# A change to a kernel

A Trainium2 kernel in Tile for eight cores. Each change is traced through the code before it is run; then its result is given, and at the end why.

## The inputs

From the reference program:

~~~python
kernel_name = 'mk_recurrent_d1_jaxref_r8_b58ba0'
_drawn_inputs = setup_float32
def setup_float32(seed: int=0):
    np.random.seed(seed)
    _w = jnp.asarray
    def _L0_attn_setup():
        import jax, jax.numpy as jnp
        import numpy as np
        EMBED_DIM = 256
        NUM_HEADS = 32
        HEAD_DIM = EMBED_DIM // NUM_HEADS
        BATCH = 2
        SEQ_LEN = 256
        key = jax.random.key(0)
        ks = jax.random.split(key, 5)
        scale = 1.0 / np.sqrt(EMBED_DIM)
        x = jax.random.normal(ks[0], (BATCH, SEQ_LEN, EMBED_DIM), dtype=jnp.float32)
        Wq = jax.random.normal(ks[1], (EMBED_DIM, EMBED_DIM), dtype=jnp.float32) * scale
        Wk = jax.random.normal(ks[2], (EMBED_DIM, EMBED_DIM), dtype=jnp.float32) * scale
        Wv = jax.random.normal(ks[3], (EMBED_DIM, EMBED_DIM), dtype=jnp.float32) * scale
        Wo = jax.random.normal(ks[4], (EMBED_DIM, EMBED_DIM), dtype=jnp.float32) * scale
        return {'x': x, 'Wq': Wq, 'Wk': Wk, 'Wv': Wv, 'Wo': Wo}
    _L0_attn_in = _L0_attn_setup()
    def _L0_ffn_setup():
        import jax, jax.numpy as jnp
        import numpy as np
        N_GROUP = 8
        TOPK_GROUP = 3
        TOP_K = 6
        ROUTED_SCALE = 1.0
        key = jax.random.key(0)
        ks = jax.random.split(key, 8)
        B, S, H, I, E = (2, 256, 256, 128, 32)
        SI = 2 * I
        s = 0.02
        return {'hidden_states': jax.random.normal(ks[0], (B, S, H), jnp.float32), 'gate_weight': jax.random.normal(ks[1], (E, H), jnp.float32) * s, 'w1': jax.random.normal(ks[2], (E, I, H), jnp.float32) * s, 'w2': jax.random.normal(ks[3], (E, H, I), jnp.float32) * s, 'w3': jax.random.normal(ks[4], (E, I, H), jnp.float32) * s, 'sw1': jax.random.normal(ks[5], (SI, H), jnp.float32) * s, 'sw2': jax.random.normal(ks[6], (H, SI), jnp.float32) * s, 'sw3': jax.random.normal(ks[7], (SI, H), jnp.float32) * s}
    _L0_ffn_in = _L0_ffn_setup()
    _d = {'L0_attn_x': _L0_attn_in['x'], 'L0_attn_Wq': _L0_attn_in['Wq'], 'L0_attn_Wk': _L0_attn_in['Wk'], 'L0_attn_Wv': _L0_attn_in['Wv'], 'L0_attn_Wo': _L0_attn_in['Wo'], 'L0_ffn_gate_weight': _L0_ffn_in['gate_weight'], 'L0_ffn_w1': _L0_ffn_in['w1'], 'L0_ffn_w2': _L0_ffn_in['w2'], 'L0_ffn_w3': _L0_ffn_in['w3'], 'L0_ffn_sw1': _L0_ffn_in['sw1'], 'L0_ffn_sw2': _L0_ffn_in['sw2'], 'L0_ffn_sw3': _L0_ffn_in['sw3']}
    _x0 = _d['L0_attn_x']
    _d['L0_attn_x'] = jax.random.normal(jax.random.fold_in(jax.random.key(0), 1), (8, 512, 256), dtype=_x0.dtype)
    del _x0
    return _d
def setup_float32(seed=0):
    import zlib
    import numpy as np
    out = dict(_drawn_inputs(seed))
    spreads = {}
    factors = {'L0_attn_Wq': 7.196,
     'L0_attn_Wk': 7.267,
     'L0_attn_Wv': 7.167,
     'L0_attn_Wo': 7.189,
     'L0_ffn_gate_weight': 8.0,
     'L0_ffn_w1': 8.0,
     'L0_ffn_w2': 8.0,
     'L0_ffn_w3': 8.0,
     'L0_ffn_sw1': 7.606,
     'L0_ffn_sw2': 7.551,
     'L0_ffn_sw3': 7.53}
    for name, (base, spread) in spreads.items():
        noise = np.random.default_rng([zlib.crc32(name.encode()), seed]).standard_normal(out[name].shape)
        drawn = base * np.exp(spread * noise) if base else spread * noise
        out[name] = jnp.asarray(drawn.astype(out[name].dtype))
    for name, factor in factors.items():
        out[name] = (out[name] * factor).astype(out[name].dtype)
    return out
def setup_inputs():
    return {k: jnp.asarray(v).astype(jnp.bfloat16) for k, v in setup_float32(0).items()}
~~~

## The kernel

This version passes the check below.

~~~python
import numpy as np
import concourse.bass as bass
import concourse.tile as tile
from concourse import mybir
from concourse.libnrt import PhysicalAddress
from concourse.masks import make_identity, make_upper_triangular
from concourse.replica_groups import get_dma_mask_from_physical, logical_to_physical_core_id
BF = mybir.dt.bfloat16
F32 = mybir.dt.float32
F32R = mybir.dt.float32r
ALU = mybir.AluOpType
ACT = mybir.ActivationFunctionType
X = mybir.AxisListType.X
GROUPS = [list(range(8))]
ALL = ("core_a", "core_b", "hbm")
def input_shard_spec():
    return {
        "L0_attn_x": (ALL, None, None),
        "L0_ffn_sw1": (ALL, None),
        "L0_ffn_sw2": (ALL, None),
        "L0_ffn_sw3": (ALL, None),
        "L0_attn_Wv": (ALL, None),
    }
ENG = mybir.EngineType
NTANH = 3
NDIRECT = 3
CAP = 128
ND = 5
def kernel(tc: tile.TileContext, ins: dict, outs: list) -> None:
    nc = tc.nc
    with tc.manual_schedule(engines={ENG.PE, ENG.Activation, ENG.DVE, ENG.Pool, ENG.SP}):
        _body(tc, nc, ins, outs[0])
def _body(tc, nc, ins, out):
    from contextlib import ExitStack
    x_d = ins["L0_attn_x"]
    act = nc.scalar.activation
    ISC = float(1.0 / np.sqrt(8.0))
    V, P_, T = nc.vector, nc.gpsimd, nc.tensor
    with ExitStack() as st:
        sb = st.enter_context(tc.sbuf_pool(name="sb", bufs=1))
        wk = st.enter_context(tc.sbuf_pool(name="wk", bufs=3))
        dr = st.enter_context(tc.tile_pool(name="dr", bufs=1, space=bass.MemoryType.DRAM))
        ps_m = st.enter_context(tc.psum_pool(name="ps_m", bufs=1))
        ps_h = st.enter_context(tc.psum_pool(name="ps_h", bufs=2))
        ps_y = st.enter_context(tc.psum_pool(name="ps_y", bufs=1))
        def S(name, shape, dt=BF):
            return sb.tile(shape, dt, name=name)
        gw = S("gw", [32, 256])
        xb = S("xb", [128, 4, 256])
        w1n = S("w1n", [128, 4, 256])
        w3n = S("w3n", [128, 4, 256])
        w2n = S("w2n", [128, 4, 2, 128])
        wq, wkk, wo = [S(n, [128, 2, 256]) for n in ("wq", "wkk", "wo")]
        sw1, sw3, sw2, wv = [S(n, [32, 256]) for n in ("sw1", "sw3", "sw2", "wv")]
        ones = S("ones", [128, 128])
        ident = S("ident", [128, 128])
        identr = S("identr", [128, 128], F32R)
        zer = S("zer", [128, 256])
        scr = S("scr", [128, 1], F32)
        epst = S("epst", [128, 1], F32)
        wsend = S("wsend", [128, 4, 768])
        wt = S("wt", [128, 4, 8, 768])
        wall = [wt[:, c] for c in range(4)]
        wa0, wb0 = wt[:, 0, :, 0:512], wt[:, 0, :, 512:768]
        ssend = S("ssend", [128, 8, 32])
        sall = S("sall", [128, 8, 8, 32])
        shT = S("shT", [128, 8, 256])
        s_sb = S("s_sb", [128, 4, 256])
        pieces = [(0, 2), (2, 2)]
        o_sb = S("osb", [128, 4, 256])
        osb = [o_sb[:, j0 : j0 + n] for j0, n in pieces]
        oall = [S(f"oall{i}", [128, 7, n, 256]) for i, (j0, n) in enumerate(pieces)]
        pid = nc.sync.partition_id()
        ld = nc.sync.dma_start
        for j in (0, 2):
            nc.scalar.dma_start(out=xb[:, j : j + 2], in_=x_d[0, :, :].rearrange("(p j) e -> p j e", j=4)[:, j : j + 2])
        nc.scalar.dma_start(out=gw[:], in_=ins["L0_ffn_gate_weight"][:, :])
        w1v = ins["L0_ffn_w1"].rearrange("(c r) i h -> i r c h", r=8)[:, bass.ds(pid, 1)].rearrange("i r c h -> i (r c) h")
        w3v = ins["L0_ffn_w3"].rearrange("(c r) i h -> i r c h", r=8)[:, bass.ds(pid, 1)].rearrange("i r c h -> i (r c) h")
        w2v = ins["L0_ffn_w2"].rearrange("(c r) (k p) i -> p r c k i", r=8, p=128)[:, bass.ds(pid, 1)].rearrange("p r c k i -> p (r c) k i")
        def ldw(ld, a, b):
            ld(out=w1n[:, a:b], in_=w1v[:, a:b])
            ld(out=w3n[:, a:b], in_=w3v[:, a:b])
            for e in range(a, b):
                ld(out=w2n[:, e], in_=w2v[:, e])
        def ldk(t, key):
            ld(out=t[:], in_=ins[key].rearrange("(k p) f -> p k f", p=128))
        ldw(ld, 0, 1)
        ldw(ld, 1, 2)
        ldw(ld, 2, 3)
        for t, key in ((sw1, "L0_ffn_sw1"), (sw3, "L0_ffn_sw3"), (sw2, "L0_ffn_sw2"), (wv, "L0_attn_Wv")):
            ld(out=t[:], in_=ins[key][:, :])
        ldk(wkk, "L0_attn_Wk")
        ldk(wq, "L0_attn_Wq")
        cc = st.enter_context(tc.collective(
            replica_groups=GROUPS, shared_outs=[w[:] for w in [wt, sall] + oall], sems=16))
        V.memset(zer[:], 0.0)
        V.memset(scr[:], 1.0)
        V.memset(ones[:], 1.0)
        V.memset(epst[:], 1e-5)
        V.memset(oall[0][:], 0.0)
        act(out=scr[:], in_=scr[:], func=ACT.Sqrt)
        y_g = [(0,), (1,), (2, 3), (4,)]
        y_r = {}
        for gs in y_g:
            t = dr.tile([1 + 128 * len(gs), 256], BF, name=f"y_r{gs[0]}")
            ld(out=t[0:1, :], in_=zer[0:1, :])
            for i, g in enumerate(gs):
                y_r[g] = (t, 1 + 128 * i)
        make_identity(nc, ident[:])
        tri = S("tri", [128, 128])
        make_upper_triangular(nc, tri[:], diag=False)
        iota = S("iota", [128, 256, 2])
        iota1 = S("iota1", [128, 256])
        P_.iota(iota1[:], pattern=[[1, 256]], base=0, channel_multiplier=0, allow_small_or_imprecise_dtypes=True)
        P_.tensor_copy(out=iota[:], in_=iota1[:].unsqueeze(2).to_broadcast([128, 256, 2]))
        P_.tensor_copy(out=identr[:], in_=ident[:])
        slot = S("slot", [128, 1], F32)
        P_.iota(slot[:], pattern=[[0, 1]], base=0, channel_multiplier=1, allow_small_or_imprecise_dtypes=True)
        def warm(n, wps):
            for _ in range(n):
                T.matmul(wps[:], zer[:, 0:128], zer[:], start=True, stop=True)
        rr = [0]
        def hp(shape, dt, name):
            rr[0] += 1
            k = rr[0] % 3
            if k == 0:
                return mp(shape, dt, name)
            return ps_h.tile(shape, dt, name=name, tag=("h1", "h3")[k - 1])
        def cp(eng, o, i):
            if eng is nc.scalar:
                eng.copy(out=o, in_=i)
            else:
                eng.tensor_copy(out=o, in_=i)
        def transposes(blocks, dst, eng, name, alloc=None, shape=None):
            n = len(blocks)
            w = blocks[0].shape[0]
            p = (alloc or hp)([128, n, w], BF, name)
            for q, b in enumerate(blocks):
                T.transpose(p[:, q, :], b, ident[:w, :w])
            cp(eng, dst, p[:].rearrange("p (k j) t -> p k j t", j=shape[2]) if shape else p[:])
        mk = [0, 2]
        def mp(shape, dt, name):
            mk[0] += 1
            if mk[1] == 0:
                return ps_m.tile(shape, dt, name=name, tag="m1")
            if mk[1] == 3:
                return ps_m.tile(shape, dt, name=name, tag="m0") if mk[0] % 2 else ya(shape, dt, name)
            return ps_m.tile(shape, dt, name=name, tag=f"m{mk[0] % mk[1]}")
        def ya(shape, dt, name):
            return ps_y.tile(shape, dt, name=name, tag="ya")
        def yb(shape, dt, name):
            return ps_y.tile(shape, dt, name=name, tag="yb")
        pk = [1]
        def pp(shape, dt, name):
            pk[0] += 1
            return (yb if pk[0] % 2 else mp)(shape, dt, name)
        gT = S("gT", [128, 2, 32])
        xrT = S("xrT", [128, 2, 512])
        def e_xrT(jp):
            transposes([xb[:, j, k * 128 : (k + 1) * 128] for k in range(2) for j in (jp, jp + 1)],
                       xrT[:, :, jp * 128 : jp * 128 + 256].rearrange("p k (j t) -> p k j t", j=2), nc.scalar, f"xrp{jp}",
                       shape=[128, 2, 2, 128])
        e_xrT(0)
        transposes([gw[:, q * 128 : (q + 1) * 128] for q in range(2)], gT[:], nc.scalar, "gTp")
        e_xrT(2)
        st6 = S("st6", [128, 4, 6], F32)
        mv = S("mv", [128, 4, 2], F32)
        for j in range(4):
            V.bn_stats(out=st6[:, j, :], in_=xb[:, j, :])
        for j in range(4):
            V.bn_aggr(out=mv[:, j, :], in_=st6[:, j, :])
        rstd = S("rstd", [128, 4], F32)
        std = S("std", [128, 4], F32)
        act(out=std[:], in_=mv[:, :, 1], func=ACT.Sqrt, bias=epst[:])
        def wblocks(c):
            b = [w1n[:, c, k * 128 : (k + 1) * 128] for k in range(2)]
            b += [w3n[:, c, k * 128 : (k + 1) * 128] for k in range(2)]
            return b + [w2n[:, c, k, :] for k in range(2)]
        def weights(c, eng, alloc=None, q0=0):
            transposes(wblocks(c)[q0:], wsend[:, c, q0 * 128 :].rearrange("p (q i) -> p q i", i=128), eng, f"wp{c}", alloc)
        winc = [None] * 6
        def wsendout(c):
            d, src = {0: (wa0, wsend[:, 0, 0:512]), 4: (wb0, wsend[:, 0, 512:768]),
                      5: (sall[:].rearrange("p r q i -> p r (q i)"), ssend[:].rearrange("p q i -> p (q i)"))}.get(
                          c) or (wall[c], wsend[:, c, :])
            winc[c] = cc.remote_dma_broadcast_einops(d, src, remote_sem=cc.sems[c], repeat="R p f -> S p R f")
        def wwait(c):
            dst = {0: wa0, 4: wb0, 5: sall[:]}[c] if c in (0, 4, 5) else wall[c]
            cc.wait_inc(cc.sems[c], winc[c], acquire=[dst])
            if c == 5:
                for a, b in ((0, 4), (6, 8)):
                    P_.tensor_copy(out=shT[:, a:b].rearrange("p q (r i) -> p q r i", r=8),
                                   in_=sall[:, :, a:b].rearrange("p r q i -> p q r i"))
        xc = S("xc", [128, 3, 256], F32)
        P_.tensor_tensor(out=xc[:], in0=xb[:, 1:4, :], in1=mv[:, 1:4, 0:1].to_broadcast([128, 3, 256]),
                         op=ALU.subtract)
        b0 = wblocks(0)
        wp0a = hp([128, 4, 128], BF, "wp0a")
        for q in range(4):
            T.transpose(wp0a[:, q, :], b0[q], ident[:])
        gs_ps = yb([128, 1, 32], F32, "gs_ps")
        for k in range(2):
            T.matmul(gs_ps[:, 0, :], ones[:], gT[:, k, :], start=(k == 0), stop=(k == 1))
        mg = S("mg", [128, 4, 32], F32)
        V.tensor_tensor(out=mg[:], in0=gs_ps[:].to_broadcast([128, 4, 32]),
                        in1=mv[:, :, 0:1].to_broadcast([128, 4, 32]), op=ALU.mult)
        cp(nc.scalar, wsend[:, 0, 0:512].rearrange("p (q i) -> p q i", q=4), wp0a[:])
        lg_ps = hp([128, 4, 32], F32, "lg_ps")
        for j in range(4):
            for k in range(2):
                T.matmul(lg_ps[:, j, :], xrT[:, k, j * 128 : (j + 1) * 128], gT[:, k, :],
                         start=(k == 0), stop=(k == 1))
        transposes(b0[4:], wsend[:, 0, 512:768].rearrange("p (q i) -> p q i", q=2), nc.scalar, "wp0b")
        act(out=scr[:], in_=scr[:], func=ACT.Exp)
        wsendout(0)
        wsendout(4)
        w1_ps = ya([128, 4, 128], BF, "w1_ps")
        for q, b in enumerate(wblocks(1)[:4]):
            T.transpose(w1_ps[:, q, :], b, ident[:])
        wps2 = yb([128, 256], F32, "wps2")
        warm(1, wps2)
        w2_ps = ps_m.tile([128, 8, 128], BF, name="w2_ps", tag="m0")
        for q, b in enumerate(wblocks(1)[4:]):
            T.transpose(w2_ps[:, 6 + q, :], b, ident[:])
        def w2_blocks(a, b):
            for q in range(a, b):
                T.transpose(w2_ps[:, q, :], wblocks(2)[q], ident[:])
        w2_blocks(0, 2)
        xnb = S("xnb", [128, 4, 256])
        def e_xnb(j):
            V.tensor_scalar(out=xnb[:, j, :], in0=xb[:, j, :], scalar1=mv[:, j, 0:1], scalar2=rstd[:, j : j + 1],
                            op0=ALU.subtract, op1=ALU.mult)
        nmr = S("nmr", [128, 1], F32)
        L = S("L", [128, 4, 32], F32)
        V.tensor_tensor(out=L[:], in0=lg_ps[:], in1=mg[:], op=ALU.subtract)
        V.reciprocal(out=rstd[:], in_=std[:])
        xnr = S("xnr", [128, 4, 256], F32R)
        xnT = S("xnT", [128, 2, 512])
        P_.tensor_tensor(out=xnr[:, 1:4, :], in0=xc[:], in1=rstd[:, 1:4].unsqueeze(2).to_broadcast([128, 3, 256]),
                         op=ALU.mult)
        wq32 = S("wq32", [128, 2, 256], F32R)
        wk32 = S("wk32", [128, 2, 256], F32R)
        gm = S("gm", [128, 4, 8], F32)
        V.tensor_reduce(out=gm[:].rearrange("p j g -> p (j g)"),
                        in_=L[:].rearrange("p j (g q) -> p (j g) q", q=4), axis=X, op=ALU.max)
        V.scalar_tensor_tensor(out=nmr[:], in0=mv[:, 1, 0:1], scalar=-1.0, in1=rstd[:, 1:2], op0=ALU.mult, op1=ALU.mult)
        act(out=xnb[:, 1, :], in_=xb[:, 1, :], func=ACT.Identity, bias=nmr[:], scale=rstd[:, 1:2])
        g8 = S("g8", [128, 4, 8], F32)
        for j in range(4):
            V.max(out=g8[:, j, :], in_=gm[:, j, :])
        ex = S("ex", [128, 4, 32], F32)
        msk = S("msk", [128, 4, 8])
        V.tensor_tensor(out=msk[:], in0=gm[:], in1=g8[:, :, 2:3].to_broadcast([128, 4, 8]), op=ALU.is_ge)
        nb = S("nb", [128, 4], F32)
        V.scalar_tensor_tensor(out=nb[:], in0=g8[:, :, 0], scalar=-1.0, in1=rstd[:], op0=ALU.mult, op1=ALU.mult)
        zz = S("zz", [128, 4], F32)
        rank_ps = ps_m.tile([128, 4, 8], F32, name="rank_ps", tag="m1")
        T.matmul(rank_ps[:].rearrange("p j g -> p (j g)"), tri[:], msk[:].rearrange("p j g -> p (j g)"),
                 start=True, stop=False, skip_group_check=True)
        for j in (1, 3):
            T.matmul(rank_ps[:, j, :], ones[:], msk[:, j - 1, :], start=False, stop=True, skip_group_check=True)
        w2_blocks(2, 4)
        warm(1, wps2)
        w2_blocks(4, 6)
        def e_ex(j):
            act(out=ex[:, j, :], in_=L[:, j, :], func=ACT.Exp, bias=nb[:, j : j + 1], scale=rstd[:, j : j + 1],
                accum_out=zz[:, j : j + 1])
        for j in range(2):
            e_ex(j)
        cp(nc.scalar, wsend[:, 1, 0:512].rearrange("p (q i) -> p q i", q=4), w1_ps[:])
        ind = S("ind", [128, 4, 8], F32)
        V.tensor_tensor(out=ind[:], in0=gm[:], in1=g8[:, :, 2:3].to_broadcast([128, 4, 8]), op=ALU.is_lt)
        e_xnb(0)
        posb = S("posb", [128, 2, 8, 2])
        for h in range(2):
            V.scalar_tensor_tensor(out=posb[:, h].rearrange("p g j -> p j g"), in0=ind[:, 2 * h : 2 * h + 2, :],
                                   scalar=1000.0, in1=rank_ps[:, 2 * h : 2 * h + 2, :], op0=ALU.mult, op1=ALU.add)
        Gt = S("Gt", [128, 2, 8, 128, 2])
        Sg = S("Sg", [128, 2, 8, 2, 128])
        pos_d = dr.tile([2, 16, 128], BF, name="pos_d")
        posT = S("posT", [32, 128])
        def e_pos():
            ps = ps_m.tile([32, 128], BF, name="pos_ps", tag="m1")
            T.transpose(ps[:], posb[:].rearrange("p h g j -> p (h g j)"), ident[:])
            V.tensor_copy(out=posT[:], in_=ps[:])
            ld(out=pos_d[:].rearrange("h r t -> (h r) t"), in_=posT[:])
        def pos_all(half, g0=0, g1=8, ld=ld):
            ld(out=Sg[:, half, g0:g1].rearrange("p g j t -> p (g j) t"),
               in_=pos_d[half, 2 * g0 : 2 * g1].partition_broadcast(128))
        def e_Sg(half, g0, g1, eng=V):
            v = Sg[:, half, g0:g1].rearrange("p g j t -> p (g j t)")
            eng.tensor_scalar(out=v, in0=v, scalar1=slot[:, 0:1], scalar2=None, op0=ALU.is_equal)
        def onehots(half, g0, g1):
            V.tensor_tensor(out=Gt[:, half, g0:g1],
                            in0=iota[:, 0:128, :].unsqueeze(1).to_broadcast([128, g1 - g0, 128, 2]),
                            in1=posb[:, half, g0:g1, :].unsqueeze(2).to_broadcast([128, g1 - g0, 128, 2]),
                            op=ALU.is_equal)
        onehots(0, 0, 2)
        ml = S("ml", [128, 4, 32], F32)
        V.scalar_tensor_tensor(
            out=ml[:].rearrange("p j (g q) -> p (j g) q", q=4),
            in0=ind[:].rearrange("p j g -> p (j g)").unsqueeze(2).to_broadcast([128, 32, 4]),
            scalar=-1e30, in1=L[:].rearrange("p j (g q) -> p (j g) q", q=4), op0=ALU.mult, op1=ALU.add)
        e_pos()
        V.tensor_scalar(out=xnr[:, 0, :], in0=xb[:, 0, :], scalar1=mv[:, 0, 0:1], scalar2=rstd[:, 0:1],
                        op0=ALU.subtract, op1=ALU.mult)
        m8 = S("m8", [128, 4, 8], F32)
        for j in range(4):
            V.max(out=m8[:, j, :], in_=ml[:, j, :])
        xg = S("xg", [128, 16, 2, 128])
        csl = S("csl", [128, 2, 32])
        ixb = S("ixb", [128, 8])
        ixu = S("ixu", [128, 8], mybir.dt.uint32)
        def xr(g):
            return w3n[:, g - 2, :] if g < 6 else w1n[:, g - 6, :]
        x_r = dr.tile([256, 256], BF, name="x_r")
        csl1 = S("csl1", [128, 4])
        dg = {i: S(f"dg{i}", [128, 4, 128]) for i in (1, 2)}
        cT = S("cT", [32, 2, 128])
        ce_d = dr.tile([2, 32, 128], BF, name="ce_d")
        cebc = S("cebc", [128, 64, 128])
        def gather(ps, half, onehot_of):
            for k in range(2):
                for jj in range(2):
                    T.matmul(ps[:, k, :], xnb[:, half * 2 + jj, k * 128 : (k + 1) * 128], onehot_of(jj),
                             start=(jj == 0), stop=(jj == 1))
        def prep_x(half, gs, eng=None, alloc=None):
            n = len(gs)
            ps = (alloc or pp)([128, n, 2, 128], F32, "xg_ps")
            for i, g in enumerate(gs):
                gather(ps[:, i], half, lambda jj: Gt[:, half, g, :, jj])
            cp(eng or nc.scalar, xg[:, half * 8 + gs[0] : half * 8 + gs[0] + n], ps[:])
        prep_x(0, [0, 1], nc.scalar, hp)
        e_ex(2)
        e_ex(3)
        sel = S("sel", [128, 4, 32], F32)
        ss = S("ss", [128, 4], F32)
        den = S("den", [128, 4], F32)
        comb = S("comb", [128, 4, 8, 5])
        def e_sel(j):
            V.scalar_tensor_tensor(out=sel[:, j, :], in0=ml[:, j, :], scalar=m8[:, j, 5:6], in1=ex[:, j, :],
                                   op0=ALU.is_ge, op1=ALU.mult, accum_out=ss[:, j : j + 1])
        def e_den(js):
            V.scalar_tensor_tensor(out=den[:, js], in0=zz[:, js], scalar=1e-20, in1=ss[:, js], op0=ALU.mult, op1=ALU.add)
        def e_recip(js):
            V.reciprocal(out=den[:, js], in_=den[:, js])
        def e_comb(js):
            for j in range(js.start, js.stop):
                V.tensor_scalar(out=comb[:, j, :, 0:4], in0=sel[:, j, :].rearrange("p (g q) -> p g q", q=4),
                                scalar1=den[:, j : j + 1], scalar2=None, op0=ALU.mult)
        first, second = slice(0, 2), slice(2, 4)
        e_sel(0)
        e_sel(1)
        e_den(first)
        onehots(1, 0, 2)
        e_recip(first)
        e_comb(first)
        e_sel(2)
        e_sel(3)
        e_den(second)
        P_.tensor_copy(out=xnb[:, 2:4, :], in_=xnr[:, 2:4, :])
        G = S("G", [128, 2, 256], F32R)
        def e_ce(half, eng, alloc=mp):
            tiles = [(half, g) for g in range(8)] + ([(1, 0)] if half == 0 else [])
            n = len(tiles)
            ps = alloc([128, n, 5], F32, "csl_ps")
            for i, (hf, g) in enumerate(tiles):
                for jj in range(2):
                    T.matmul(ps[:, i, :], Gt[:, hf, g, :, jj], comb[:, hf * 2 + jj, g, :],
                             start=(jj == 0), stop=(jj == 1))
            cp(eng, csl[:].rearrange("p h c -> p (h c)")[:, half * 32 : half * 32 + 4 * n].rearrange("p (g q) -> p g q", q=4),
               ps[:, :, 0:4])
            if half:
                cp(eng, ixb[:], ps[:, :, 4])
            if half == 0:
                diag(dg[2], csl[:, 1, 0:4])
        def e_tok():
            for j in range(4):
                P_.iota(comb[:, j, :, 4], pattern=[[0, 8]], base=128 * (j % 2), channel_multiplier=1,
                        allow_small_or_imprecise_dtypes=True)
        def rows_out():
            ld(out=x_r[:].rearrange("(j p) e -> p j e", p=128), in_=xnb[:, 2:4])
        def rows_in(gs):
            P_.tensor_copy(out=ixu[:, gs[0] : gs[-1] + 1], in_=ixb[:, gs[0] : gs[-1] + 1])
            for g in gs:
                P_.indirect_dma_start(out=xr(g), out_offset=None, in_=x_r[:],
                                      in_offset=bass.IndirectOffsetOnAxis(ap=ixu[:, g : g + 1], axis=0))
        def prep_r(gs, alloc=None):
            n = len(gs)
            ps = (alloc or pp)([128, n, 2, 128], BF, "xr_ps")
            for i, g in enumerate(gs):
                for k in range(2):
                    T.transpose(ps[:, i, k, :], xr(g)[:, k * 128 : (k + 1) * 128], ident[:])
            cp(nc.scalar, xg[:, 8 + gs[0] : 8 + gs[0] + n], ps[:])
        def diag(dst, c):
            P_.tensor_tensor(out=dst[:], in0=ident[:].unsqueeze(1).to_broadcast([128, 4, 128]),
                             in1=c.unsqueeze(2).to_broadcast([128, 4, 128]), op=ALU.mult)
        def e_c(g):
            ps = ya([128, 4], F32, "c_ps")
            for jj in range(2):
                T.matmul(ps[:], Gt[:, 0, g, :, jj], comb[:, jj, g, 0:4], start=(jj == 0), stop=(jj == 1))
            cp(V, csl1[:], ps[:])
            diag(dg[1], csl1[:])
        def e_ceT(half, eng, alloc=mp):
            ps = alloc([32, 128], BF, "cT_ps")
            T.transpose(ps[:], csl[:, half], ident[:])
            cp(eng, cT[:, half], ps[:])
            ld(out=ce_d[half], in_=cT[:, half])
            for lo, hi in ((4, 16),) if half else ((8, 12), (12, 16)):
                ld(out=cebc[:, half * 32 + lo : half * 32 + hi, :], in_=ce_d[half, lo:hi, :].partition_broadcast(128))
            if half:
                pos_all(1, 0, 4)
        def e_ce4():
            ld(out=cebc[:, 24:32, :], in_=ce_d[0, 24:32, :].partition_broadcast(128))
            pos_all(0, 6, 8)
        def e_ce3():
            nc.scalar.dma_start(out=cebc[:, 48:56, :], in_=ce_d[1, 16:24, :].partition_broadcast(128))
        def e_ce5():
            pos_all(1, 4, 8, nc.scalar.dma_start)
            nc.scalar.dma_start(out=cebc[:, 56:64, :], in_=ce_d[1, 24:32, :].partition_broadcast(128))
        def e_ce2():
            nc.scalar.dma_start(out=wo[:], in_=ins["L0_attn_Wo"].rearrange("(k p) f -> p k f", p=128))
            nc.scalar.dma_start(out=cebc[:, 16:24, :], in_=ce_d[0, 16:24, :].partition_broadcast(128))
            pos_all(0, 5, 6, nc.scalar.dma_start)
        def e_gate():
            P_.tensor_copy(out=gate[:], in_=zrow[:, 0:1])
            wsendout(2)
        def e_w2():
            cp(V, wsend[:, 2, :].rearrange("p (q i) -> p q i", q=6), w2_ps[:, 0:6])
            mk[0], mk[1] = 1, 2
        def e_w1():
            cp(nc.scalar, wsend[:, 1, 512:768].rearrange("p (q i) -> p q i", q=2), w2_ps[:, 6:8])
            wsendout(1)
            e_tok()
            P_.tensor_copy(out=wk32[:], in_=wkk[:])
            P_.tensor_copy(out=wq32[:], in_=wq[:])
        def e_xnT():
            ps = mp([128, 2, 4, 128], BF, "xnT_ps")
            for k in range(2):
                for j in range(4):
                    T.transpose(ps[:, k, j, :], xnb[:, j, k * 128 : (k + 1) * 128], ident[:])
            cp(V, xnT[:].rearrange("p k (j t) -> p k j t", j=4), ps[:])
        G_ps = yb([128, 2, 256], F32, "G_ps")
        for eb in range(2):
            for n, j in enumerate((1, 2, 3, 0)):
                T.matmul(G_ps[:, eb, :], xnr[:, j, eb * 128 : (eb + 1) * 128], xnr[:, j, :],
                         start=(n == 0), stop=(n == 3))
        M = S("M", [128, 2, 256], F32R)
        ldw(ld, 3, 4)
        A = S("A", [128, 2, 256])
        smax = S("smax", [128, 2], F32)
        gate = S("gate", [128, 1], F32)
        zrow = S("zrow", [128, 2], F32)
        att = {}
        def e_ssend():
            ps = ya([128, 8, 32], BF, "ssp")
            for q in range(8):
                src = (sw1, sw3, sw2, wv)[q // 2]
                T.transpose(ps[:, q, :], src[:, (q % 2) * 128 : (q % 2 + 1) * 128], ident[:32, :32])
            cp(nc.scalar, ssend[:], ps[:])
            wsendout(5)
        def e_M():
            M_ps = yb([128, 2, 256], F32, "M_ps")
            for eb in range(2):
                for k in range(2):
                    T.matmul(M_ps[:, eb, :], G[:, k, eb * 128 : (eb + 1) * 128], wk32[:, k, :],
                             start=(k == 0), stop=(k == 1))
            e_ceT(0, nc.scalar)
            cp(nc.scalar, M[:], M_ps[:])
        def e_S():
            S_ps = yb([128, 2, 256], F32, "S_ps")
            for eb in range(2):
                for k in range(2):
                    T.matmul(S_ps[:, eb, :], wq32[:, k, eb * 128 : (eb + 1) * 128], M[:, k, :],
                             start=(k == 0), stop=(k == 1))
            V.tensor_reduce(out=smax[:], in_=S_ps[:], axis=X, op=ALU.max)
            V.tensor_scalar(out=smax[:], in0=smax[:], scalar1=-ISC, scalar2=None, op0=ALU.mult)
            att["S"] = S_ps
        def e_exp():
            S_ps = att["S"]
            for eb in range(2):
                act(out=A[:, eb, :], in_=S_ps[:, eb, :], func=ACT.Exp, bias=smax[:, eb : eb + 1], scale=ISC,
                    accum_out=zrow[:, eb : eb + 1])
        SH = -1
        def units(g):
            if g == SH:
                return [([shT[:, k, q * 128 : (q + 1) * 128] for k in range(2)],
                         [shT[:, 2 + k, q * 128 : (q + 1) * 128] for k in range(2)],
                         sall[:, :, 4 + q, :]) for q in range(2)]
            r = []
            for q in range(4):
                w = wt[:, g // 2, g % 2 * 4 + q, :]
                r.append(([w[:, k * 128 : (k + 1) * 128] for k in range(2)],
                          [w[:, 256 + k * 128 : 256 + (k + 1) * 128] for k in range(2)], w[:, 512:768]))
            return r
        def weigh(ps, g, half, onehot_of):
            for q in range(4):
                for jj in range(2):
                    j = half * 2 + jj
                    T.matmul(ps[:, q, :], comb[:, j, g, q : q + 1].to_broadcast([128, 128]),
                             onehot_of(jj), start=(jj == 0), stop=(jj == 1))
        def hidden(g, rhs, nk, cbc_of, tanh=False, mid=(), keep=False, pre=(), btw=()):
            us = units(g)
            nu = len(us)
            h1 = ps_h.tile([128, nu, nk], F32, name="h1", tag="h1")
            h3 = ps_h.tile([128, nu, nk], F32, name="h3", tag="h3")
            for q, (a, b, _) in enumerate(us):
                for k in range(2):
                    T.matmul(h1[:, q, :], a[k], rhs[k], start=(k == 0), stop=(k == 1))
            for q, (a, b, _) in enumerate(us):
                if q == 2:
                    for f in btw:
                        f()
                for k in range(2):
                    T.matmul(h3[:, q, :], b[k], rhs[k], start=(k == 0), stop=(k == 1))
            gt = wk.tile([128, nu, nk], BF, name="g", tag="g")
            h = hsb if keep else wk.tile([128, nu, nk], BF, name="h", tag="h")
            if tanh:
                th = wk.tile([128, nu, nk], F32, name="th", tag="th")
                act(out=th[:], in_=h1[:], func=ACT.Tanh, scale=0.5)
                V.scalar_tensor_tensor(out=gt[:], in0=th[:], scalar=1.0, in1=h1[:], op0=ALU.add, op1=ALU.mult)
            else:
                act(out=gt[:], in_=h1[:], func=ACT.Silu)
            for f in pre:
                f()
            cbc = cbc_of()
            for f in mid:
                f()
            if cbc is None:
                V.tensor_tensor(out=h[:], in0=h3[:], in1=gt[:], op=ALU.mult)
                return h, lambda: None
            u = wk.tile([128, nu, nk], BF, name="u", tag="u")
            V.tensor_tensor(out=u[:], in0=h3[:], in1=cbc, op=ALU.mult)
            return h, lambda: V.tensor_tensor(out=h[:], in0=u[:], in1=gt[:], op=ALU.mult)
        ys, yt = [None, None], [None]
        steps = ([(0, 0), (1, 0), (0, 1), (2, 0), (3, 0), (SH, 0), (SH, 1)] + [(g, 0) for g in range(4, 8)]
                 + [(g, 1) for g in range(1, 8)])
        hsb = S("hsb", [128, 2, 256])
        def front(i):
            g, half = steps[i]
            if g == SH:
                return hidden(g, [xnT[:, k, half * 256 : half * 256 + 256] for k in range(2)], 256, lambda: None, keep=half == 1)
            def cbc_of():
                if i < NDIRECT:
                    ps = mp([128, 4, 128], F32, "cb_ps")
                    if i:
                        for q in range(4):
                            T.matmul(ps[:, q, :], ones[:], dg[i][:, q, :], start=True, stop=True)
                    else:
                        weigh(ps, g, half, lambda jj: Gt[:, half, g, :, jj])
                    cb = wk.tile([128, 4, 128], BF, name="cb", tag="cb")
                    act(out=cb[:], in_=ps[:], func=ACT.Copy, scale=0.5 if i < NTANH else 1.0)
                    return cb[:]
                r0 = (half * 8 + g) * 4
                return cebc[:, r0 : r0 + 4, :]
            return hidden(g, [xg[:, half * 8 + g, k, :] for k in range(2)], 128, cbc_of, tanh=i < NTANH,
                          mid=mids.get(i, []), pre=pres.get(i, []), btw=[lambda: e_c(1), lambda: onehots(0, 2, 4), lambda: e_recip(second)] if i == 0 else [])
        ygb = [S(f"ygb{g}", [128, 256]) for g in range(8)]
        y_base = S("y_base", [128, ND, 2], F32)
        y_ok = S("y_ok", [128, ND, 2], F32)
        y_idx = S("y_idx", [128, ND, 2], mybir.dt.uint32)
        def y0b(g):
            return w1n[:, g - 1] if g in (3, 4) else w2n[:, min(g, 3)].rearrange("p k i -> p (k i)")
        def y_index():
            pos = posb[:, 0, 0:ND, :]
            P_.iota(y_base[:], pattern=[[0, ND], [0, 2]], base=1, channel_multiplier=0, allow_small_or_imprecise_dtypes=True)
            P_.memset(y_base[:, 3], float(y_r[3][1]))
            P_.tensor_tensor(out=y_base[:], in0=y_base[:], in1=pos, op=ALU.add)
            P_.tensor_scalar(out=y_ok[:], in0=pos, scalar1=127.5, scalar2=None, op0=ALU.is_lt)
            P_.tensor_tensor(out=y_base[:], in0=y_base[:], in1=y_ok[:], op=ALU.mult)
            P_.tensor_copy(out=y_idx[:], in_=y_base[:])
        def y_out(gs, ld=ld):
            for g in gs:
                ld(out=y_r[g][0][y_r[g][1] : y_r[g][1] + 128, :], in_=y0b(g))
        def y_tok(g):
            return cebc[:, 4 * g : 4 * g + 4, :].rearrange("p (j a) t -> p j (a t)", j=2)
        def y_in(gs):
            for g in gs:
                for jj in range(2):
                    P_.indirect_dma_start(out=y_tok(g)[:, jj, :], out_offset=None, in_=y_r[g][0][:],
                                          in_offset=bass.IndirectOffsetOnAxis(ap=y_idx[:, g, jj : jj + 1], axis=0))
        def y_add(eng, g):
            y = wk.tile([128, 2, 256], F32, name="ysum", tag="th")
            eng.tensor_tensor(out=y[:], in0=y_tok(0) if g == 1 else att["y"][:], in1=y_tok(g), op=ALU.add)
            att["y"] = y
        def reduce(g, half, h, alloc):
            yg_ps = alloc([128, 256], F32, "yg_ps")
            us = units(g)
            for q in range(4):
                T.matmul(yg_ps[:], h[:, q, :], us[q][2], start=(q == 0), stop=(q == 3))
            if half == 0 and g < ND:
                cp(nc.scalar, y0b(g), yg_ps[:])
                return None
            yg = ygb[g] if half else wk.tile([128, 256], BF, name="yg", tag="yg")
            cp(nc.scalar, yg[:], yg_ps[:])
            return yg
        def scatter(half, yg, slots, jjs=(0, 1)):
            first = ys[half] is None
            if first and half:
                mk[1] = 1
                b = ps_m.tile([128, 256], F32, name="yl", tag="m1")
                ys[1] = [yb([128, 256], F32, "y")[:], b[:]]
                V.memset(b[:], 0.0)
            for jj in jjs:
                T.matmul(ys[half][jj], slots(jj), yg, start=first and jj == 0, stop=False,
                         skip_group_check=True)
        def back(i, h):
            g, half = steps[i]
            if g != SH:
                yg = reduce(g, half, h, mp)
                if (half == 0 and g >= ND) or (half and g >= 1):
                    pend_s.append((i, yg))
                return
            if half == 0:
                shared(half, h)
        def shared(half, h, jjs=(0, 1)):
            us = units(SH)
            first = ys[half] is None
            if first:
                y = ya([128, 2, 256], F32, "y")
                ys[0] = [y[:, 0, :], y[:, 1, :]]
                yt[0] = y
            for jj in jjs:
                for q in range(2):
                    T.matmul(ys[half][jj], h[:, q, jj * 128 : (jj + 1) * 128], us[q][2],
                             start=first and jj == 0 and q == 0, stop=False,
                             skip_group_check=True)
        def pop_s():
            i, yg = pend_s.pop(0)
            g, half = steps[i]
            do_scatter(g, half, yg, (0,) if half else (0, 1))
            if half:
                pend_j.append((g, yg))
        def pop_j(n):
            for _ in range(n):
                g, yg = pend_j.pop(0)
                do_scatter(g, 1, yg, (1,))
        def do_scatter(g, half, yg, jjs=(0, 1)):
            scatter(half, yg[:], lambda jj: Sg[:, half, g, jj, :], jjs)
        I32 = mybir.dt.int32
        ov = S("ov", [128, 8, 2, 2], F32)
        ovm = S("ovm", [128, 9], F32)
        ovb = S("ovb", [128, 9])
        flag = S("flag", [1, 9], I32)
        def e_over():
            for h in range(2):
                V.scalar_tensor_tensor(out=ov[:, :, h].rearrange("p g j -> p j g"), in0=ind[:, 2 * h : 2 * h + 2, :],
                                       scalar=-2000.0, in1=posb[:, h].rearrange("p g j -> p j g"),
                                       op0=ALU.mult, op1=ALU.add)
            V.tensor_reduce(out=ovm[:, 0:8], in_=ov[:].rearrange("p g h j -> p g (h j)"), axis=X, op=ALU.max)
            V.tensor_reduce(out=ovm[:, 8:9], in_=ovm[:, 0:8], axis=X, op=ALU.max)
            V.tensor_scalar(out=ovb[:], in0=ovm[:], scalar1=127.5, scalar2=None, op0=ALU.is_ge)
        def e_flag():
            ps = yb([1, 9], F32, "flag_ps")
            T.matmul(ps[:], ones[:, 0:1], ovb[:], start=True, stop=True)
            V.tensor_copy(out=flag[:], in_=ps[:])
        def e_load():
            att["flag"] = load_flag(flag[0:1, 8:9])
        def load_flag(f):
            return nc.values_load(f, engines=[ENG.PE, ENG.Activation, ENG.DVE, ENG.Pool, ENG.SP], min_val=0, max_val=128)
        G1, x1, s1 = [S(n, [128, 2, 128]) for n in ("G1", "x1", "s1")]
        gt1, u1, hh1 = [S(n, [128, 4, 128]) for n in ("gt1", "u1", "hh1")]
        yg1 = S("yg1", [128, 256])
        pos1 = S("pos1", [128, 2, 2], F32)
        comb1 = S("comb1", [128, 4, 4])
        c1 = S("c1", [128, 4], F32)
        def e_hint():
            tc.mark_branch_hint_location("rest", engines=[ENG.PE, ENG.Activation, ENG.DVE, ENG.Pool, ENG.SP])
        def e_rest():
            h1 = ps_h.tile([128, 4, 128], F32, name="h1", tag="h1")
            h3 = ps_h.tile([128, 4, 128], F32, name="h3", tag="h3")
            pm = mp([128, 4, 128], F32, "rest_ps")
            for t in (h1, h3, pm):
                V.tensor_copy(out=t[:, 0, 0:1], in_=zer[:, 0:1])
            pflat = pm[:, 0:2, :].rearrange("p a f -> p (a f)")
            with tc.If(att["flag"] > 0, label="rest"):
                with tc.For_i(0, 8) as g:
                    here = load_flag(flag[0:1, bass.ds(g, 1)])
                    with tc.If(here > 0):
                        V.tensor_copy(out=wsend[:], in_=wt[:].rearrange("p c (k q) f -> p (c k) q f", q=4)
                                      [:, bass.ds(g, 1)].rearrange("p o q f -> p (o q) f"))
                        V.tensor_copy(out=pos1[:], in_=posb[:, :, bass.ds(g, 1), :].rearrange("p h o j -> p h (o j)"))
                        V.tensor_copy(out=comb1[:], in_=comb[:, :, bass.ds(g, 1), 0:4].rearrange("p j o q -> p j (o q)"))
                        for half in range(2):
                            for jj in range(2):
                                V.tensor_scalar(out=G1[:, jj, :], in0=iota[:, 128:256, 0], scalar1=pos1[:, half, jj : jj + 1],
                                                scalar2=None, op0=ALU.is_equal)
                            gather(pm[:, 0:2, :], half, lambda jj: G1[:, jj, :])
                            for jj in range(2):
                                T.matmul(pm[:, 2 + jj, :], G1[:, jj, :], ident[:], start=True, stop=True)
                            cp(nc.scalar, x1[:], pm[:, 0:2, :])
                            cp(nc.scalar, s1[:], pm[:, 2:4, :])
                            for jj in range(2):
                                T.matmul(pm[:, 0, 0:4], G1[:, jj, :], comb1[:, half * 2 + jj, :], start=(jj == 0), stop=(jj == 1))
                            cp(nc.scalar, c1[:], pm[:, 0, 0:4])
                            for k in range(2):
                                T.matmul(h1[:], x1[:, k, :], wsend[:, :, k * 128 : (k + 1) * 128], start=(k == 0), stop=(k == 1))
                            for k in range(2):
                                T.matmul(h3[:], x1[:, k, :], wsend[:, :, 256 + k * 128 : 256 + (k + 1) * 128],
                                         start=(k == 0), stop=(k == 1))
                            act(out=gt1[:], in_=h1[:], func=ACT.Silu)
                            V.tensor_tensor(out=u1[:], in0=h3[:], in1=c1[:].unsqueeze(2).to_broadcast([128, 4, 128]), op=ALU.mult)
                            V.tensor_tensor(out=u1[:], in0=u1[:], in1=gt1[:], op=ALU.mult)
                            for q in range(4):
                                T.matmul(pm[:, q, :], u1[:, q, :], ident[:], start=True, stop=True)
                            cp(nc.scalar, hh1[:], pm[:])
                            for q in range(4):
                                T.matmul(pflat, hh1[:, q, :], wsend[:, q, 512:768], start=(q == 0), stop=(q == 3))
                            cp(nc.scalar, yg1[:], pflat)
                            scatter(half, yg1[:], lambda jj: s1[:, jj, :])
        def finish_sum():
            ysum = wk.tile([128, 2, 256], F32, name="ysum", tag="th")
            gl = wk.tile([128, 2, 256], BF, name="gl", tag="gl")
            V.tensor_tensor(out=ysum[:], in0=att["y"][:], in1=yt[0][:], op=ALU.add)
            att["gl"], att["y"] = gl, ysum
        def finish_act():
            act(out=att["gl"][:], in_=att["y"][:], func=ACT.Silu)
        def finish_z():
            att["z"] = wk.tile([128, 2, 256], BF, name="z", tag="z")
            V.tensor_tensor(out=att["z"][:], in0=att["gl"][:], in1=s_sb[:, 0:2, :], op=ALU.mult)
        def finish(half):
            j0, nt = pieces[half]
            gl = att["gl"] if half == 0 else wk.tile([128, nt, 256], BF, name="gl", tag="gl")
            z = att["z"] if half == 0 else wk.tile([128, nt, 256], BF, name="z", tag="z")
            if half == 0:
                V.tensor_tensor(out=osb[0], in0=z[:], in1=xb[:, 0:2, :], op=ALU.add)
            else:
                cols = [slice(0, 128), slice(128, 256)]
                for jj in range(2):
                    for c in cols:
                        act(out=gl[:, jj, c], in_=ys[1][jj][:, c], func=ACT.Silu)
                    for c in cols:
                        V.tensor_tensor(out=z[:, jj, c], in0=gl[:, jj, c], in1=s_sb[:, 2 + jj, c], op=ALU.mult)
                    for c in cols:
                        V.tensor_tensor(out=osb[1][:, jj, c], in0=z[:, jj, c], in1=xb[:, 2 + jj, c], op=ALU.add)
            if half == 0:
                send_to_first(0, [(6, oall[0][:], osb[0])])
            else:
                send_to_first(1, [(7 + jj, oall[1][:, :, jj], osb[1][:, jj]) for jj in range(2)])
        def route(core, target):
            p, q = logical_to_physical_core_id(core), logical_to_physical_core_id(target)
            return get_dma_mask_from_physical(p, q), PhysicalAddress.from_phys(q)
        def send_to_first(half, parts):
            for arm in tc.SwitchCoreId([ENG.Pool], n=128):
                rank = arm.logical % 8
                first = arm.logical - rank
                mask, to = route(arm.logical, first)
                if rank != 0:
                    if half == 1:
                        P_.memset(oall[1][:], 0.0)
                    for sem, dst, src in parts:
                        cc.remote_dma(dst[:, rank - 1], src, remote_sem=cc.sems[sem],
                                      pid=to.pnc, routing_id=arm.pa.rid, dma_engine_mask=mask)
                else:
                    for sem, dst, src in parts:
                        inc = sum(bin(route(first + r, first)[0]).count("1") for r in range(1, 8))
                        cc.wait_inc(cc.sems[sem], inc, acquire=[dst])
        wos = S("wos", [128, 2, 256])
        P = S("P", [128, 2, 256])
        Rt = S("Rt", [128, 2, 256])
        def e_wos():
            V.reciprocal(out=zrow[:], in_=zrow[:])
            for eb in range(2):
                V.tensor_scalar(out=wos[:, eb, :], in0=wo[:, eb, :], scalar1=zrow[:, eb : eb + 1],
                                scalar2=None, op0=ALU.mult)
        def e_P():
            P_ps = yb([128, 2, 256], F32, "P_ps")
            for fb in range(2):
                for k in range(2):
                    T.matmul(P_ps[:, fb, :], A[:, k, fb * 128 : (fb + 1) * 128], wos[:, k, :],
                             start=(k == 0), stop=(k == 1))
            cp(nc.scalar, P[:], P_ps[:])
        def e_R():
            R_ps = mp([128, 2, 256], F32, "R_ps")
            for eb in range(2):
                for k in range(2):
                    T.matmul(R_ps[:, eb, :], shT[:, 6 + k, eb * 128 : (eb + 1) * 128], P[:, k, :], start=(k == 0), stop=(k == 1))
            cp(nc.scalar, Rt[:], R_ps[:])
        def e_s(js):
            n = len(js)
            s_ps = mp([128, n, 256], F32, "s_ps")
            for i, j in enumerate(js):
                for k in range(2):
                    T.matmul(s_ps[:, i, :], xnT[:, k, j * 128 : (j + 1) * 128], Rt[:, k, :],
                             start=(k == 0), stop=(k == 1))
            cp(nc.scalar, s_sb[:, js[0] : js[0] + n, :], s_ps[:])
        def send(c, eng, alloc=mp):
            weights(c, eng, alloc)
            wsendout(c)
        wwait(0)
        wwait(4)
        mids = {0: [lambda: cp(nc.scalar, G[:], G_ps[:])], 2: [e_S]}
        pres = {0: [e_w1]}
        hooks = {
            1: [lambda: prep_x(0, [2, 3], alloc=ya), lambda: prep_x(1, [0, 1], alloc=yb)],
            2: [lambda: wwait(5)],
            3: [e_xnT, e_ce2],
            4: [lambda: prep_x(0, [4, 5], alloc=yb), lambda: send(3, nc.scalar), lambda: y_out([1]), rows_out, lambda: y_in([1])],
            5: [lambda: y_out([2]), e_ce4, e_wos, lambda: wwait(2), e_over],
            6: [lambda: y_out([3]), lambda: e_ce(1, V), e_P, lambda: rows_in(range(2, 8)), lambda: y_in([2, 3])],
            7: [lambda: e_ceT(1, V), lambda: prep_x(0, [6, 7]), lambda: wwait(3)],
            8: [e_flag, e_R],
            9: [lambda: e_s([0, 1]), e_load, lambda: y_out([4], nc.scalar.dma_start), lambda: y_in([4])],
            10: [e_hint, lambda: prep_r([2, 3])],
            11: [lambda: prep_r([4, 5])],
            13: [e_ce5],
            14: [finish_z],
            15: [lambda: e_s([2])],
        }
        ends = {1: [lambda: y_out([0]), lambda: e_ce(0, nc.scalar, ya), e_M, e_w2, e_ssend, lambda: wwait(1)], 2: [e_exp, e_gate, y_index, lambda: y_in([0])],
                13: [finish_act], 14: [lambda: prep_r([6, 7], alloc=mp)]}
        late = {
            0: [lambda: onehots(0, 4, 8), lambda: e_comb(second)],
            3: [lambda: onehots(1, 2, 8)],
            6: [lambda: e_Sg(0, 5, 6)],
            9: [lambda: e_Sg(0, 6, 8)],
            10: [lambda: y_add(V, 1)],
            11: [lambda: e_Sg(1, 0, 4), lambda: y_add(V, 2), lambda: y_add(P_, 3), lambda: y_add(P_, 4)],
            12: [e_ce3],
            13: [lambda: finish_sum()],
            14: [lambda: e_Sg(1, 4, 6), lambda: finish(0), lambda: e_Sg(1, 6, 8, P_)],
        }
        mk[1] = 0
        pend_b, pend_s, pend_j = [], [], []
        for i in range(len(steps)):
            h, product = front(i)
            if i == 14:
                mk[0], mk[1] = 0, 3
            for f in hooks.get(i, []):
                f()
            product()
            for f in late.get(i, []):
                f()
            while len(pend_s) > (2 if i < 4 else 0):
                pop_s()
            while len(pend_b) > (1 if i >= 16 else 0):
                back(*pend_b.pop(0))
            if i == 12:
                do_scatter(0, 1, ygb[0], (0,))
                pend_j.append((0, ygb[0]))
            for f in ends.get(i, []):
                f()
            pend_b.append((i, h))
            if i == 12:
                e_rest()
        back(*pend_b.pop(0))
        shared(1, hsb, (0,))
        while pend_s[1:]:
            pop_s()
        back(*pend_b.pop(0))
        pop_s()
        e_s([3])
        pop_j(2)
        pop_s()
        pop_j(6)
        shared(1, hsb, (1,))
        finish(1)
        ov_ = out.rearrange("r (p j) e -> p r j e", j=4)
        nc.sync.dma_start(out=ov_[:, 1:8, 0:2], in_=oall[0][:])
        nc.scalar.dma_start(out=ov_[:, 0, :], in_=o_sb[:])
        for jj in range(2):
            (nc.scalar if jj else nc.sync).dma_start(out=ov_[:, 1:8, 2 + jj], in_=oall[1][:, :, jj])
~~~

## The check

Each version is built for the chip and then run in the instruction-level simulator with its race detector on. The run must end, and the outputs must be finite and agree with the reference within bounds. A version can fail by a data race, a semaphore race, a deadlock, NaN or inf, wrong values, a read of memory that it has not written, or a refusal by the build. The simulator fills memory that was never written with NaN and refuses most reads of bytes that still belong to an earlier tile. Tile gives a tile its slot at its first write; tiles of one tag take their slots in the order in which the code first writes them, while other ready work may be reordered; a deadlock over slots is found when the kernel is built. The race detector takes semaphore waits and drains, with what follows from them, as order. Queue order serves between TensorE's matmuls and transposes, except in the row-tile case below; on another engine it does not order a compute instruction's write after an earlier compute instruction's read, whatever the distance. It also counts as data races, when nothing orders them, two engines on one PSUM bank and 32-partition quadrant, reads included; two matmuls from different row tiles of one tiling mode into one bank and quadrant; and two Pool instructions in which different Q7 cores both read or both write the same 16 partitions, the cores being counted from each operand's start partition. A wait on an engine's compute instruction covers its earlier compute instructions. Most reads of SBUF or PSUM bytes last written under another tensor's name are refused, padding included.

## Change 1, to the kernel above

~~~diff
--- before.py
+++ after.py
@@ -98,7 +98,6 @@
         V.memset(scr[:], 1.0)
         V.memset(ones[:], 1.0)
         V.memset(epst[:], 1e-5)
-        V.memset(oall[0][:], 0.0)
         act(out=scr[:], in_=scr[:], func=ACT.Sqrt)
         y_g = [(0,), (1,), (2, 3), (4,)]
         y_r = {}
@@ -288,9 +287,9 @@
         def pos_all(half, g0=0, g1=8, ld=ld):
             ld(out=Sg[:, half, g0:g1].rearrange("p g j t -> p (g j) t"),
                in_=pos_d[half, 2 * g0 : 2 * g1].partition_broadcast(128))
-        def e_Sg(half, g0, g1, eng=V):
+        def e_Sg(half, g0, g1):
             v = Sg[:, half, g0:g1].rearrange("p g j t -> p (g j t)")
-            eng.tensor_scalar(out=v, in0=v, scalar1=slot[:, 0:1], scalar2=None, op0=ALU.is_equal)
+            V.tensor_scalar(out=v, in0=v, scalar1=slot[:, 0:1], scalar2=None, op0=ALU.is_equal)
         def onehots(half, g0, g1):
             V.tensor_tensor(out=Gt[:, half, g0:g1],
                             in0=iota[:, 0:128, :].unsqueeze(1).to_broadcast([128, g1 - g0, 128, 2]),
@@ -752,6 +751,8 @@
                     for sem, dst, src in parts:
                         cc.remote_dma(dst[:, rank - 1], src, remote_sem=cc.sems[sem],
                                       pid=to.pnc, routing_id=arm.pa.rid, dma_engine_mask=mask)
+                    if half == 0:
+                        P_.memset(oall[0][:], 0.0)
                 else:
                     for sem, dst, src in parts:
                         inc = sum(bin(route(first + r, first)[0]).count("1") for r in range(1, 8))
@@ -819,7 +820,8 @@
             11: [lambda: e_Sg(1, 0, 4), lambda: y_add(V, 2), lambda: y_add(P_, 3), lambda: y_add(P_, 4)],
             12: [e_ce3],
             13: [lambda: finish_sum()],
-            14: [lambda: e_Sg(1, 4, 6), lambda: finish(0), lambda: e_Sg(1, 6, 8, P_)],
+            14: [lambda: e_Sg(1, 4, 6), lambda: finish(0)],
+            15: [lambda: e_Sg(1, 6, 8)],
         }
         mk[1] = 0
         pend_b, pend_s, pend_j = [], [], []
~~~

### Trace

1. The hunks in order.
- Setup: `V.memset(oall[0][:], 0.0)` is removed. It touched SBUF tile `oall0`, [128, 7, 2, 256] bf16, on VectorE.
- `e_Sg`: the `eng` parameter goes, and the one-hot compare over `Sg` always runs on VectorE.
- `send_to_first`: arms with `rank != 0` and `half == 0` issue `P_.memset(oall[0][:], 0.0)` after their `cc.remote_dma`.
- `late`: entry 14 loses `e_Sg(1, 6, 8, P_)`, and a new entry 15 runs `e_Sg(1, 6, 8)`. No pool tag, bank, shape or semaphore number changes.

2. Who writes `oall[0]` on rank 0 once the early memset is gone? The final load `in_=oall[0][:]` reads all seven slices. Each rank r from 1 to 7 sends `osb[0]`, [128, 2, 256], to `dst[:, rank - 1]`. Rank 1 fills slice 0, rank 4 slice 3, rank 7 slice 6, so 7 × 512 elements cover all 3584. Rank 0 waits for the sum of the seven mask counts on `cc.sems[6]` with `acquire=[dst]`, and `dst` is the whole tile. The wait is untouched, so rank 0 reads nothing unwritten.

3. Who writes `oall[0]` on ranks 1 to 7? No core targets them, since every send goes to `first`. Their only writer is the new memset, over the full tile. All 128 arms are enumerated, `rank = arm.logical % 8`, and the call `send_to_first(0, [(6, oall[0][:], osb[0])])` passes `half` as 0, so the branch is taken once. Those cores emit finite zeros.

4. Does a memset after the send destroy data? The source is `osb[0]`, a slice of `o_sb`, a different tile. The destination named in `cc.remote_dma` lies on `to.pnc`, the first core; the memset writes the issuing core's copy. No memset of `oall[0]` now exists on rank 0, so an arriving slice cannot be overwritten there.

5. Can the memset block? If the destination view counts locally as an access to `oall[0]`, the memset waits for this core's own send. The send needs `osb[0]`, written by VectorE just before the switch. Rank 0's Pool waits only for senders, and no sender waits for an instruction that rank 0's Pool issues later. There is no cycle. How `remote_dma` enters the tracking is not printed; either reading leaves the chain acyclic.

6. Is the memset ordered before the output load? `nc.sync.dma_start(out=ov_[:, 1:8, 0:2], in_=oall[0][:])` follows in program order and names the same tile, so a generated semaphore wait on Pool covers it. The write is a compute instruction, not a DMA with partial counts. Tile generates those waits for tracked tiles, manual ordering of engines included.

7. Are the Pool neighbours safe? The next Pool write is `P_.memset(oall[1][:], 0.0)` in half 1, to another tile. Both memsets start at partition 0, so core k handles partitions 16k to 16k+15 in each. The target is SBUF bf16, which Pool may write; the Trainium skill's page on GPSIMD lists memset among its operations.

8. Is `e_Sg(1, 6, 8)` still early enough? Steps 11 to 17 are (1,1) to (7,1), so g = 6 is step 16 and g = 7 is step 17. `back(16, h)` runs no earlier than trip 16's end, and the scatter follows `reduce`. The compare is traced in trip 15 after `product()`, ahead of both. Its columns, `Sg[:, 1, 6:8]`, are read first by `slots(jj)` for g = 6, so TensorE waits for VectorE.

9. Is its input loaded? `e_ce5` at hook 13 issues `pos_all(1, 4, 8, nc.scalar.dma_start)`, which fills g = 4 to 7. `pos_d` was written in `e_pos`. The load depends on no later VectorE work, so VectorE cannot stall for ever. `slot` comes from the setup `P_.iota`.

10. Is the operand form legal on VectorE? `e_Sg(1, 4, 6)` has the same form: SBUF bf16 in and out at equal addresses, and an fp32 [128, 1] scalar. The overlap is exact, not shifted, so the two-port hazard in the Trainium skill's VectorE page, which concerns partial overlap, does not arise. All operands start at partition 0. Remaining callers pass three arguments, so no call still supplies `eng`.

11. Does hook 15 interact? `e_s([2])` writes `s_sb` through ScalarE and touches no `Sg` byte.

12. Forecast: no fault found. The riskiest new access is the Pool memset after the send; `if rank != 0` together with `pid=to.pnc` keeps it off the tile that receives data. The residual doubt is the unprinted tracking inside the switch. The version should pass.

Verdict before the run: it passes the check (chance of passing: 85 in 100).

### Result

The version passed the check.

## Why change 1 passed

A near version failed with a data race:

~~~text
concourse.bass_interp.WorkerRaceCondition: Worker process crashed during simulation: 1 (exit code 1)
Worker 1 raised bass_rust.RaceCondition: Multi-core race on oall0_138: prior op issued by core 0, current op issued by core 4 (detected on core 0)
WRITE(oall0_138) without proper synchronization with prior op WRITE(oall0_138) which is core 0 Pool instruction #37, but this WRITE is only synchronized with core 0 Pool instructions through #34.
Prior Instruction I-639 :  PL Memset out=[dt.bfloat16@oall0_138_set+1536:[[3584, 128], [1, 2048]]] mode=Const constant=0  update:S[Pool_88]++1 layer=timed_kernel
[cut]
~~~

From that version to this one:

~~~diff
--- before.py
+++ after.py
@@ -288,7 +288,7 @@
             ld(out=Sg[:, half, g0:g1].rearrange("p g j t -> p (g j) t"),
                in_=pos_d[half, 2 * g0 : 2 * g1].partition_broadcast(128))
-        def e_Sg(half, g0, g1, eng=V):
+        def e_Sg(half, g0, g1):
             v = Sg[:, half, g0:g1].rearrange("p g j t -> p (g j t)")
-            eng.tensor_scalar(out=v, in0=v, scalar1=slot[:, 0:1], scalar2=None, op0=ALU.is_equal)
+            V.tensor_scalar(out=v, in0=v, scalar1=slot[:, 0:1], scalar2=None, op0=ALU.is_equal)
         def onehots(half, g0, g1):
             V.tensor_tensor(out=Gt[:, half, g0:g1],
@@ -423,6 +423,4 @@
             nc.scalar.dma_start(out=cebc[:, 16:24, :], in_=ce_d[0, 16:24, :].partition_broadcast(128))
             pos_all(0, 5, 6, nc.scalar.dma_start)
-        def e_zero(a, b):
-            P_.memset(oall[0][:, a:b], 0.0)
         def e_gate():
             P_.tensor_copy(out=gate[:], in_=zrow[:, 0:1])
@@ -754,4 +752,6 @@
                         cc.remote_dma(dst[:, rank - 1], src, remote_sem=cc.sems[sem],
                                       pid=to.pnc, routing_id=arm.pa.rid, dma_engine_mask=mask)
+                    if half == 0:
+                        P_.memset(oall[0][:], 0.0)
                 else:
                     for sem, dst, src in parts:
@@ -810,5 +810,5 @@
             15: [lambda: e_s([2])],
         }
-        ends = {1: [lambda: y_out([0]), lambda: e_ce(0, nc.scalar, ya), e_M, e_w2, e_ssend, lambda: e_zero(0, 3), lambda: wwait(1)], 2: [e_exp, e_gate, y_index, lambda: y_in([0]), lambda: e_zero(3, 7)],
+        ends = {1: [lambda: y_out([0]), lambda: e_ce(0, nc.scalar, ya), e_M, e_w2, e_ssend, lambda: wwait(1)], 2: [e_exp, e_gate, y_index, lambda: y_in([0])],
                 13: [finish_act], 14: [lambda: prep_r([6, 7], alloc=mp)]}
         late = {
@@ -821,5 +821,6 @@
             12: [e_ce3],
             13: [lambda: finish_sum()],
-            14: [lambda: e_Sg(1, 4, 6), lambda: finish(0), lambda: e_Sg(1, 6, 8, P_)],
+            14: [lambda: e_Sg(1, 4, 6), lambda: finish(0)],
+            15: [lambda: e_Sg(1, 6, 8)],
         }
         mk[1] = 0
~~~

It could most easily break on core 0, whose `oall[0]` seven other cores write remotely. A local zero fill there must be ordered before each arriving write. The new `P_.memset(oall[0][:], 0.0)` stands under `if rank != 0`, so core 0 never fills that tile. Ranks 1 to 7 fill only their own copies, which no core targets because `pid=to.pnc` is always the first core. Core 0's seven slices all arrive by `dst[:, rank - 1]`, and its output load waits through `acquire=[dst]`.

The near version filled it on every core with `e_zero(0, 3)` and `e_zero(3, 7)` on Pool. The message's memset at offset 1536 with 2048 elements is `e_zero(3, 7)`: 3 × 512 and 4 × 512. Core 4 writes slice 3, elements 1536 to 2047, inside it. Core 4 was ordered after core 0's Pool only through #34, and the memset is #37. The rule, from the message: a remote write needs order after the receiver's own earlier write. The message does not say what would give that order; it is inferred that a later send by the receiver does so only if it follows the fill's completion.

In the starting kernel the fill ran on VectorE at setup. `e_w2` copies on VectorE later, and `wsendout(2)` sends those bytes, which likely carried the order.

On a chip. No chip run of this version is shown, and a pass in the simulator leaves that open.

The trace in hindsight. The forecast was right. Steps 3 and 4 decided it: ranks 1 to 7 are never targets, and "No memset of `oall[0]` now exists on rank 0" names exactly the conflict that the near version met.

Step 5 is false in "Rank 0's Pool waits only for senders": `cc.wait_inc` here executes nothing and holds no engine; core 0's later accesses to the acquired buffer wait. The absence of a cycle stands. Step 2's "Rank 0 waits" is loose in the same way: what waits is the output load after the switch, so its conclusion holds.

Step 5 left the tracking of `remote_dma` open; the run shows no deadlock or race from it. Step 6 rested on generated waits for the output load, and the pass agrees. The counts of 3584 elements and of steps 16 and 17 are right.

To carry over. When a local fill of a buffer that other cores write remotely moves to another engine or time, check on the receiving core that a signal reaching each sender follows the fill's completion, or that the receiver does not fill it at all.
